# A change to a kernel

A Trainium2 kernel in raw Bass for eight cores. Each change is traced through the code before it is run; then its result is given, and at the end why.

## The inputs

From the reference program:

~~~python
kernel_name = 'mk_hybrid_d1_jaxref_r8_c9af60'
~~~

The reference program's inputs, by name, type and shape, before any split over the cores:

~~~text
L0_attn_a_hidden_states: float32 [8, 256, 128]
L0_attn_a_in_proj_w: float32 [512, 128]
L0_attn_a_conv_w: float32 [256, 1, 4]
L0_attn_a_conv_b: float32 [256]
L0_attn_a_A_log: float32 [4]
L0_attn_a_dt_w: float32 [4, 256]
L0_attn_a_dt_b: float32 [4]
L0_attn_a_B_w: float32 [256, 256]
L0_attn_a_C_w: float32 [256, 256]
L0_attn_a_D: float32 [4]
L0_attn_a_ln_w: float32 [256]
L0_attn_a_ln_b: float32 [256]
L0_attn_a_out_proj_w: float32 [128, 256]
L0_attn_b_W_DQ: float32 [64, 8]
L0_attn_b_W_UQ: float32 [8, 64]
L0_attn_b_W_DKV: float32 [128, 8]
L0_attn_b_W_UKV: float32 [16, 128]
L0_attn_b_W_QR: float32 [64, 8]
L0_attn_b_W_KR: float32 [64, 8]
L0_attn_b_W_O: float32 [8, 8]
L0_attn_b_q_norm_w: float32 [8]
L0_attn_b_k_norm_w: float32 [8]
L0_ffn_shared_w1: float32 [512, 128]
L0_ffn_shared_w2: float32 [128, 512]
L0_ffn_experts_w1: float32 [8, 512, 128]
L0_ffn_experts_w2: float32 [8, 128, 512]
L0_ffn_gate_w: float32 [8, 128]
~~~

## The kernel

This version passes the check below. Parts that the changes do not touch are left out, as marked.

~~~python
from contextlib import ExitStack
import numpy as np
import concourse.bass as bass
from concourse import mybir
F32 = mybir.dt.float32
F32R = mybir.dt.float32r
BF16 = mybir.dt.bfloat16
U32 = mybir.dt.uint32
I32 = mybir.dt.int32
ALU = mybir.AluOpType
ACT = mybir.ActivationFunctionType
AX = mybir.AxisListType
CORES = 8
P = 128
LN_EPS = 1e-5
RMS_EPS = 1.1920929e-07
MASKED = -1e30
def hybrid_kernel(nc, x, front_w, mamba_w, moe_w, latent_w, low_w, w_o_t, out):
    C, D = x.shape[1], x.shape[2]
    T = C * P
    KI, NH, TAPS = 2, 4, 4
    DI = KI * P
    HP = DI // NH
# ... lines 24 to 27 left out
    H = 16
    HD = D // H
    HG = 4
    NG = H // HG
# ... lines 32 to 37 stand in the diff
    RING = 4
    assert C == 2 and D == P and HALF == T and NE == 8
    with ExitStack() as ctx:
        def sb(name, shape, dt=F32, stack=ctx):
            return stack.enter_context(nc.sbuf_tensor(name, shape, dt))
        def sem(name):
            return ctx.enter_context(nc.semaphore(name))
        PS = ctx.enter_context(nc.psum_tensor("PS", [P, 8, 512], F32))
        X = sb("X", [P, C, D])
        ident = sb("ident", [P, 2 * P])
        ln_st = sb("ln_st", [P, C, 6])
        ln_mv = sb("ln_mv", [P, C, 2])
# ... lines 50 to 57 stand in the diff
        head_of = sb("head_of", [P, H])
        head_in = sb("head_in", [P, 2 * HG])
        w_hi = sb("w_hi", [P, 1 + NE, 2, HID], F32R)
        w_lo = sb("w_lo", [P, 1 + NE, 2, HID], F32R)
# ... lines 62 to 82 left out
        small = sb("small", [HD, NSEC * HD])
        av = sb("av", [HD, HD])
        rep8 = sb("rep8", [HD, H, HD])
        wa_rep = sb("wa_rep", [P, NSEC * HD])
        w_all = sb("w_all", [P, NSEC + 1, HG, HD])
# ... lines 88 to 115 left out
        v_half, v, nabs, vp, q, u, lg, DT_s, la, AB = (sb(f"dt_{n}", [P, C, NH], stack=mamba)
                                                       for n in ("half", "v", "nabs", "vp", "q", "u", "lg", "DT", "la", "AB"))
# ... lines 118 to 124 left out
        dec = sb("dec", [P, NH, DEC], stack=mamba)
        mix = sb("mix", [P, NH, DEC], stack=mamba)
# ... lines 127 to 133 left out
        attn = ExitStack()
        xa_t = sb("xa_t", [P, T], stack=attn)
        sq = sb("sq", [P, TILES, 2 * HG * HD], stack=attn)
        ss = sb("ss", [P, TILES, 2, HG], stack=attn)
        k1 = sb("k1", [P, TILES, HG, HD], stack=attn)
        k2 = sb("k2", [P, TILES, HG, HD], stack=attn)
        q1 = sb("q1", [P, TILES, HG, HD], stack=attn)
        q_pad = sb("q_pad", [P, TILES, HG, SLOT], stack=attn)
# ... lines 142 to 150 stand in the diff
        o_r = sb("o_r", [P, 2, C, H // 2, HD], stack=attn)
        attn.close()
        s_x = sem("s_x"); s_front = sem("s_front"); s_mw = sem("s_mw"); s_aw = sem("s_aw"); s_out = sem("s_out")
        s_raw = [sem(f"s_raw{k}") for k in range(1 + NE)]
        s_hi_a = sem("s_hi_a"); s_w_lo = sem("s_w_lo")
        s_const = sem("s_const"); s_ident = sem("s_ident"); s_rep = sem("s_rep"); s_head_in = sem("s_head_in")
        s_mv = sem("s_mv"); s_ln_lg = sem("s_ln_lg"); s_rs = sem("s_rs"); s_xn = sem("s_xn")
        s_stats = sem("s_stats"); s_x1 = sem("s_x1"); s_xb = sem("s_xb")
        s_zero = sem("s_zero"); s_xn_ps = sem("s_xn_ps"); s_xnt_a = sem("s_xnt_a"); s_xnt_d = sem("s_xnt_d")
        s_xc_ps = sem("s_xc_ps"); s_z_ps = sem("s_z_ps");
        s_tap_row = sem("s_tap_row"); s_w_tap = sem("s_w_tap"); s_tap = sem("s_tap")
        s_z = sem("s_z"); s_zt_ps = sem("s_zt_ps"); s_zt = sem("s_zt"); s_wo = sem("s_wo");
        s_skip = sem("s_skip"); s_v_ps = sem("s_v_ps")
        s_turn_w = sem("s_turn_w"); s_xs = sem("s_xs"); s_ea = sem("s_ea")
        s_nabs = sem("s_nabs"); s_u = sem("s_u"); s_lg = sem("s_lg")
        s_la = sem("s_la"); s_ab = sem("s_ab"); s_b_ps = sem("s_b_ps"); s_c_ps = sem("s_c_ps")
        s_bt = sem("s_bt"); s_ct = sem("s_ct"); s_xdt = sem("s_xdt")
        s_ab_ps = sem("s_ab_ps"); s_dec = sem("s_dec"); s_g_ps = sem("s_g_ps"); s_mix = sem("s_mix")
        s_y_ps = sem("s_y_ps"); s_yst = sem("s_yst"); s_ymv = sem("s_ymv"); s_ylg = sem("s_ylg"); s_yrs = sem("s_yrs")
        s_ob_ps = sem("s_ob_ps"); s_gated = sem("s_gated"); s_gt_ps = sem("s_gt_ps"); s_gt = sem("s_gt"); s_gt_d = sem("s_gt_d"); s_o_ps = sem("s_o_ps")
        s_ss = sem("s_ss"); s_sslg = sem("s_sslg"); s_rr = sem("s_rr")
        def pair(name):
            return [sem(f"{name}{m}") for m in range(2)]
        m_xt_ps = sem("m_xt_ps"); m_xh = pair("m_xh"); m_xl = sem("m_xl"); m_xt = pair("m_xt")
        m_lg_ps = sem("m_lg_ps"); m_lg = pair("m_lg"); m_gap = pair("m_gap"); m_th = pair("m_th")
        m_gates = pair("m_gates"); m_gates_ps = sem("m_gates_ps"); m_gates_t = pair("m_gates_t")
        m_gates_d = pair("m_gates_d"); m_gb = [pair(f"m_gb{i}_") for i in range(2)]
        m_up = pair("m_up"); m_hi = pair("m_hi"); m_lo = pair("m_lo"); m_down = pair("m_down")
        m_gated = pair("m_gated"); m_acc = pair("m_acc"); m_acc_ps = pair("m_acc_ps"); m_res = pair("m_res")
        s_aw_ps = sem("s_aw_ps"); s_small = sem("s_small"); s_qrow = sem("s_qrow"); s_small2 = sem("s_small2")
        s_wrep = sem("s_wrep"); s_wall = sem("s_wall"); s_rowk = sem("s_rowk"); s_pads = sem("s_pads")
# ... lines 182 to 202 stand in the diff
            return PS[:, n % RING, cols] if n < UNITS - 1 else h_last[:, cols]
        DOWN_BANKS = (4, 6, 7, 5)
        def down_bank(e):
            return DOWN_BANKS[e % len(DOWN_BANKS)]
# ... lines 207 to 217 left out
        def projected(bank, n):
            return PS[:, bank:bank + n, :].rearrange("p i (c n) -> p (i c) n", c=C)[:, :, 0:(NSEC + 1) * HG * HD]
# ... lines 220 to 226 left out
        def wide(t, b, n):
            return part(t, b).rearrange("p t j e -> p (t j) e").unsqueeze(2).broadcast_to((P, TILES // 2 * HG, n, HD))
        @block.sync
        def _(sp):
            sp.dma_start(X[0:P // 2, :, :], x[0:P // 2]).then_inc(s_x, 16)
# ... lines 232 to 254 left out
            for m in range(2):
# ... lines 256 to 258 left out
                for i, (e0, e1) in enumerate(((0, 2), (2, NE))):
# ... lines 260 to 263 left out
            sp.dma_start(out[:, 0, :], X[:, 0, :]).then_inc(s_out, 16)
            sp.wait_ge(s_out, 16 * C)
        @block.gpsimd
        def _(pool):
            def take_low(k, part):
                pool.wait_ge(s_hi_a, 2 * k + part + 1)
                pool.tensor_tensor(w_lo[:, k, part, :], raw[:, k, part, :], w_hi[:, k, part, :].bitcast(F32),
                                   ALU.subtract).then_inc(s_w_lo, 1)
            def constants():
                pool.memset(ident[:, :], 0.0).then_inc(s_const, 1)
                pool.wait_ge(s_const, 1)
                pool.affine_select(out=ident[:, 0:P], in_=ident[:, 0:P], compare_op=ALU.not_equal, fill=1.0,
                                   base=0, pattern=[[-1, P]], channel_multiplier=1).then_inc(s_ident, 1)
                pool.memset(head_of[:, :], 1.0).then_inc(s_const, 1)
                pool.wait_ge(s_ident, 1)
                pool.tensor_copy(rep8[:, :, :], ident[0:HD, 0:HD].unsqueeze(1).broadcast_to((HD, H, HD))).then_inc(s_rep, 1)
                pool.wait_ge(s_const, 2)
                pool.affine_select(out=head_of[:, :], in_=head_of[:, :], compare_op=ALU.is_ge, fill=0.0,
                                   base=0, pattern=[[-HD, H]], channel_multiplier=1).then_inc(s_const, 1)
                pool.wait_ge(s_const, 3)
                pool.affine_select(out=head_of[:, :], in_=head_of[:, :], compare_op=ALU.is_ge, fill=0.0,
                                   base=HD - 1, pattern=[[HD, H]], channel_multiplier=-1).then_inc(s_const, 1)
                pool.wait_ge(s_const, 4)
                pool.tensor_tensor(head_in[:, :], head_of[:, 0:2 * HG], head_of[:, 2 * HG:H], ALU.add).then_inc(s_head_in, 1)
                pool.wait_ge(s_head_in, 1)
                pool.tensor_tensor(head_in[:, 0:HG], head_in[:, 0:HG], head_in[:, HG:2 * HG], ALU.add).then_inc(s_head_in, 1)
            def masks():
                pool.iota(iota_i[:, :], pattern=[[1, NE]], base=0, channel_multiplier=0).then_inc(s_const, 1)
# ... lines 292 to 301 stand in the diff
                for k in range(KI):
                    pool.tensor_scalar(skip_d[:, k, :], ident[:, 0:P], skip_s[:, k:k + 1], None, ALU.mult).then_inc(s_skip, 1)
            def turning_weights():
# ... lines 305 to 309 left out
            def output_weights():
                pool.wait_ge(s_mw, 16)
                pool.tensor_copy(turn_w[:, :, 2 * HEAD - NH:2 * HEAD], dt_w_s).then_inc(s_turn_w, 1)
                for t, by in ((wo_b, ln_bs_s), (wo_w, ln_ws_s)):
                    for k in range(KI):
                        pool.tensor_scalar(t[:, k, :], w_out_s[:, k, :], by[:, k:k + 1], None, ALU.mult).then_inc(s_wo, 1)
            def attention_weights():
                pool.wait_ge(s_wrep, 1)
                pool.wait_ge(s_head_in, 2)
                pool.tensor_tensor(w_all[:, 0:NSEC, :, :], wa_rep[:, :].rearrange("p (s e) -> p s e", s=NSEC).unsqueeze(2)
                                   .broadcast_to((P, NSEC, HG, HD)),
                                   head_in[:, 0:HG].unsqueeze(1).unsqueeze(3).broadcast_to((P, NSEC, HG, HD)),
                                   ALU.mult).then_inc(s_wall, 1)
                pool.wait_ge(s_wall, 1)
                pool.wait_ge(s_rowk, 1)
                pool.tensor_tensor(w_all[:, NSEC, :, :], w_all[:, 1, :, :], row_k[:, :, :], ALU.mult).then_inc(s_wall, 1)
# ... lines 326 to 335 stand in the diff
                pool.wait_ge(s_khi, b + 1)
                pool.tensor_tensor(slots(k_pad, b, 2, 1).bitcast(F32R), wide(k2, b, 1), slots(k_pad, b, 0, 1),
                                   ALU.subtract).then_inc(s_klo, 1)
            def query_low(b):
# ... lines 340 to 355 stand in the diff
            mamba_weights()
            masks()
            output_weights()
            for k in range(1 + NE):
                for part in range(2):
                    take_low(k, part)
# ... lines 362 to 380 stand in the diff
                act.preload_act_table_set("natural_log_exp_and_others")
            def ln_root(n):
                for c in range(C):
# ... lines 384 to 386 left out
                    act.activation(ln_rs(n, c), ln_lg[:, c:c + 1], ACT.Exp, scale=-0.5).then_inc(s_rs, 1)
            def round_high(k, part):
                act.wait_ge(s_raw[k], 16)
                act.copy(w_hi[:, k, part, :], raw[:, k, part, :]).then_inc(s_hi_a, 1)
            def mamba_act():
                act.dma_start(X[P // 2:P, :, :], x[P // 2:P]).then_inc(s_x, 16)
# ... lines 393 to 396 left out
                act.copy(xn_t[:, TAPS - 1:TAPS - 1 + P], PS[:, 0, 0:P]).then_inc(s_xnt_a, 1)
# ... lines 398 to 407 left out
                act.activation(u[:, :, :], nabs[:, :, :], ACT.Exp).then_inc(s_u, 1)
# ... lines 409 to 411 left out
                act.activation(ea[:, :], a_log_s, ACT.Exp).then_inc(s_ea, 1)
                act.wait_ge(s_la, 1)
                act.activation(AB[:, :, :], la[:, :, :], ACT.Exp, scale=-1.0).then_inc(s_ab, 1)
# ... lines 415 to 443 left out
            def moe_act(m):
# ... lines 445 to 455 left out
                if m == 0:
                    act.wait_ge(s_aw_ps, 3)
                    act.copy(wa_rep[:, :], PS[:, 2, 0:NSEC * HD]).then_inc(s_wrep, 1)
                act.wait_ge(m_xl, m + 1)
                act.copy(xt[:, :].rearrange("p (c t) -> p c t", c=C), turned).then_inc(m_xt[m], 1)
# ... lines 461 to 468 left out
            def attn_act():
# ... lines 470 to 472 left out
                act.copy(xa_t[:, rows(0)], turned[:, 0, :]).then_inc(s_xat, 1)
# ... lines 474 to 480 left out
                def root(b):
                    act.wait_ge(s_sslg, b + 1)
                    act.activation(part(ss, b), part(ss, b), ACT.Exp, scale=-0.5).then_inc(s_rr, 1)
                def key_high(b):
                    act.wait_ge(s_k2, b + 1)
                    act.copy(slots(k_pad, b, 0, 2).bitcast(F32R), wide(k2, b, 2)).then_inc(s_khi, 1)
                def query_high(b):
                    act.wait_ge(s_q1, b + 1)
                    act.copy(slots(q_pad, b, 0, 3)[:, :, 0:3:2, :].bitcast(F32R), wide(q1, b, 2)).then_inc(s_qhi, 1)
                def value_columns(b):
# ... lines 491 to 514 stand in the diff
                value_columns(0)
                root(1)
# ... lines 517 to 552 stand in the diff
            moe_act(1)
            act.wait_ge(m_res[1], C)
            act.dma_start(out[:, 1, :], X[:, 1, :]).then_inc(s_out, 16)
        @block.tensor
        def _(pe):
            eye = ident[:, 0:P]
            def keep_clock(n, bank):
                for _ in range(n):
                    pe.matmul(PS[:, bank, :], still[:, 0:P], still[:, :], start=True, stop=True)
            def mamba_pe():
# ... lines 563 to 595 left out
                def turned_decays(half):
                    for h in (2 * half, 2 * half + 1):
                        for c in range(C):
                            at_ = (h % 2) * T + c * P
# ... lines 600 to 615 left out
                lanes = [slice(HP * i, HP * (i + 1)) for i in range(2)]
# ... lines 617 to 692 left out
            def moe_pe(m):
# ... lines 694 to 735 left out
                def logits_of_rows():
                    pe.wait_ge(m_xt[m], 1)
                    for c in range(C):
                        mm = pe.matmul(PS[:, 7, c * NE:(c + 1) * NE], xt[:, rows(c)], gate_w_s, start=True, stop=True)
# ... lines 740 to 768 left out
                for c in range(C):
                    pe.matmul(PS[:, 6 + c, 0:P], acc[:, rows(c)], eye, start=True, stop=False)
                for c in range(C):
# ... lines 772 to 778 stand in the diff
                    pe.transpose(turned[:, c, :], xn[:, c, :], eye).then_inc(s_xa_ps, 1)
                pe.wait_ge(s_wall, 2)
                for half in range(2):
# ... lines 782 to 790 stand in the diff
                    for c in range(C):
# ... lines 792 to 934 stand in the diff
                keep_clock(12, 6)
            mamba_pe()
            moe_pe(0)
# ... lines 938 to 940 left out
        def _(dve):
            def tile_stats(n, c):
                dve.bn_stats(ln_st[:, c, :], X[:, c, :]).then_inc(s_stats, 1)
                dve.wait_ge(s_stats, C * n + c + 1)
                dve.bn_aggr(ln_mv[:, c, :], ln_st[:, c, :]).then_inc(s_mv, 1)
            def normalise(n):
                for c in range(C):
                    dve.wait_ge(s_rs, C * n + c + 1)
                    dve.scalar_tensor_tensor(xn[:, c, :], X[:, c, :], ln_mv[:, c, 0:1], ln_rs(n, c).broadcast_to((P, D)),
                                             ALU.subtract, ALU.mult).then_inc(s_xn, 1)
            def convolution():
                dve.wait_ge(s_xc_ps, 1)
                dve.tensor_scalar(conv_o[:, :], PS[:, 3, 0:T], conv_w_s[:, 1, TAPS - 1:TAPS], conv_b_s[:, 1:2],
                                  ALU.mult, ALU.add).then_inc(s_tap, 1)
                for delay in range(1, TAPS):
                    dve.wait_ge(s_tap, delay)
                    dve.scalar_tensor_tensor(conv_o[:, delay:T], PS[:, 3, 0:T - delay],
                                             conv_w_s[:, 1, TAPS - 1 - delay:TAPS - delay], conv_o[:, delay:T],
                                             ALU.mult, ALU.add).then_inc(s_tap, 1)
            def step_sizes():
# ... lines 961 to 965 left out
                dve.scalar_tensor_tensor(nabs[:, :, :], v[:, :, :], -1.0, v[:, :, :], ALU.mult, ALU.min).then_inc(s_nabs, 1)
# ... lines 967 to 1064 left out
            def moe_dve(m):
# ... lines 1066 to 1145 left out
                for c in range(C):
                    dve.tensor_tensor(gy[:, NE % 2, rows(c)], gates_b[:, NE - 1, rows(c)], PS[:, down_bank(NE), rows(c)],
                                      ALU.mult).then_inc(m_gated[m], 1)
                for c in range(C):
                    dve.wait_ge(m_acc_ps[m], c + 1)
                    dve.tensor_tensor(X[:, c, :], X[:, c, :], PS[:, 6 + c, 0:P], ALU.add).then_inc(m_res[m], 1)
# ... lines 1152 to 1155 left out
            def attn_dve():
                normalise(2)
                dve.wait_ge(s_xa_ps, 2)
                dve.tensor_copy(xa_t[:, rows(1)], turned[:, 1, :]).then_inc(s_xat_d, 1)
                def mean_squares(b):
                    dve.wait_ge(s_sq, b + 1)
                    dve.tensor_reduce(part(ss, b).rearrange("p t s j -> p (t s j)"),
                                      sq[:, 4 * b:4 * b + 4, :].rearrange("p t (n e) -> p (t n) e", e=HD),
                                      AX.X, ALU.add).then_inc(s_ss, 1)
                def roots(b, s):
                    return part(ss, b)[:, :, s, :].unsqueeze(3).broadcast_to((P, TILES // 2, HG, HD))
                def keys(b):
                    dve.wait_ge(s_rr, b + 1)
                    dve.tensor_tensor(part(k1, b), section(b, NSEC), roots(b, 1), ALU.mult)
                    dve.tensor_tensor(part(q1, b), section(b, 0), roots(b, 0), ALU.mult).then_inc(s_q1, 1)
                def rotated(b):
                    dve.drain()
                    dve.tensor_tensor(part(k2, b), part(k1, b), section(b, 3), ALU.add).then_inc(s_k2, 1)
                def key_low(b):
# ... lines 1175 to 1212 stand in the diff
                    dve.wait_ge(s_or, half + 1)
                    dve.reciprocal(den[:, half], row_values(half)[:, :, :, HD]).then_inc(s_div, 1)
                def divided(half):
                    dve.wait_ge(s_div, 2 * half + 1)
                    dve.tensor_tensor(o_r[:, half], row_values(half)[:, :, :, 0:HD],
                                      den[:, half].unsqueeze(3).broadcast_to((P, C, H // 2, HD)), ALU.mult).then_inc(s_div, 1)
                def added(half):
                    dve.wait_ge(s_div, 2 * half + 2)
                    own = X[:, :, half * H // 2 * HD:(half + 1) * H // 2 * HD]
                    dve.tensor_tensor(own, own, o_r[:, half].rearrange("p c h e -> p c (h e)"), ALU.add).then_inc(s_ox, 1)
# ... lines 1223 to 1271 left out
~~~

## The check

Each version is built for the chip and then run in the instruction-level simulator with its race detector on. The run must end, and the outputs must be finite and agree with the reference within bounds. A version can fail by a data race, a semaphore race, a deadlock, NaN or inf, wrong values, a read of memory that it has not written, or a refusal by the build. The simulator fills memory that was never written with NaN and refuses most reads of bytes that still belong to an earlier tile.

## Change 1, to the kernel above

~~~diff
--- before.py
+++ after.py
@@ -32,6 +32,7 @@
     TILES = NG * C
     NSEC = 4
     SLOT = 32
+    BLOCKS = 3
     DEC = T + P
     N_LN = 4
     UNITS = 2 * (1 + NE)
@@ -50,8 +51,8 @@
         ln_lg = sb("ln_lg", [P, C])
         xn = sb("xn", [P, C, D])
         ident_b = sb("ident_b", [P, P], BF16)
-        mask_ts = sb("mask_ts", [P, 4, P], BF16)
-        mask_st = sb("mask_st", [P, 4, P], BF16)
+        mask_ts = sb("mask_ts", [P, BLOCKS, P], BF16)
+        mask_st = sb("mask_st", [P, C, P], BF16)
         still = sb("still", [P, 512], BF16)
         iota = sb("iota", [P, NE])
         iota_i = sb("iota_i", [P, NE], I32)
@@ -142,9 +143,8 @@
         k_pad = sb("k_pad", [P, TILES, HG, SLOT], stack=attn)
         v_pad = sb("v_pad", [P, TILES, HG, SLOT], stack=attn)
         q_t = sb("q_t", [P, 2, NG, T], F32R, stack=attn)
-        k_z = sb("k_z", [P, NG, HG, T], F32R, stack=attn)
-        k_t = sb("k_t", [P, NG, T], stack=attn)
-        neg_max = sb("neg_max", [P, NG, C, HG], stack=attn)
+        k_t = sb("k_t", [P, NG, T], F32R, stack=attn)
+        neg_max = sb("neg_max", [P, NG, HG, C], stack=attn)
         probs = sb("probs", [P, 3, HG, DEC], stack=attn)
         o_t = sb("o_t", [P, NG, T], stack=attn)
         den = sb("den", [P, 2, C, H // 2], stack=attn)
@@ -182,21 +182,26 @@
         s_xa_ps = sem("s_xa_ps"); s_xat = sem("s_xat"); s_xat_d = sem("s_xat_d"); s_qkvm_ps = sem("s_qkvm_ps"); s_sq = sem("s_sq")
         s_v = sem("s_v"); s_k2 = sem("s_k2"); s_q1 = sem("s_q1"); s_qhi = sem("s_qhi")
         s_qlo = sem("s_qlo"); s_khi = sem("s_khi"); s_klo = sem("s_klo"); s_kt_ps = sem("s_kt_ps"); s_qt_ps = sem("s_qt_ps")
-        s_qt = sem("s_qt"); s_kz_a = sem("s_kz_a"); s_klo_d = sem("s_klo_d"); s_kz_d = sem("s_kz_d"); s_kt1 = sem("s_kt1"); s_kt = sem("s_kt"); s_kz_p = sem("s_kz_p")
+        s_qt = sem("s_qt"); s_klo_d = sem("s_klo_d"); s_kt = sem("s_kt")
         s_seen = sem("s_seen"); s_m_ps = sem("s_m_ps"); s_max = sem("s_max")
-        s_nm = sem("s_nm"); s_q2_ps = sem("s_q2_ps"); s_q2 = sem("s_q2"); s_e_ps = sem("s_e_ps"); s_exp = sem("s_exp")
+        s_nm = sem("s_nm"); s_q2_ps = sem("s_q2_ps"); s_q2 = sem("s_q2"); s_q2_d = sem("s_q2_d"); s_e_ps = sem("s_e_ps"); s_exp = sem("s_exp")
         s_pv = sem("s_pv"); s_ot = sem("s_ot"); s_ot_d = sem("s_ot_d");
         s_ox = sem("s_ox"); s_or = sem("s_or"); s_div = sem("s_div")
         block = ctx.enter_context(nc.Block())
         EARLY = 4
         def rows(c):
             return slice(c * P, (c + 1) * P)
-        def m_banks(g):
-            return (0, 6) if g == 0 else (4, 2)
-        def e_banks(g):
-            return (0, 6) if g < NG - 1 else (4, 2)
-        def o_bank(g):
-            return 7 if g < NG - 1 else 3
+        M_BANKS = ((0, 1), (6, 7))
+        E_UNITS = (((0, 1), (2, 4)), ((2,), (5,)), ((3,), (2,)),
+                   ((0, 1), (4, 5)), ((2,), (2,)), ((3,), (4,)),
+                   ((0, 1), (2, 5)), ((2,), (4,)), ((3,), (2,)),
+                   ((0, 1), (4, 5)), ((2,), (2,)), ((3,), (4,)))
+        NU = len(E_UNITS) // NG
+        O_BANKS = (0, 1, 6, 7)
+        def strip(j):
+            return slice(SLOT * j, SLOT * (j + 1))
+        def causal(blocks):
+            return blocks.rearrange("p (k t) -> p k t", k=BLOCKS)[:, 0:BLOCKS:2, :]
         def chunks(n):
             return [slice(0, 2 * T)] if n < UNITS - 1 else [slice(0, T), slice(T, 2 * T)]
         def whole(n, cols):
@@ -292,10 +297,10 @@
                 pool.wait_ge(s_const, 5)
                 pool.wait_ge(s_zero, 3)
                 pool.tensor_copy(iota[:, :], iota_i[:, :]).then_inc(s_const, 1)
-                pool.affine_select(out=mask_ts[:, :, :], in_=mask_ts[:, :, :], compare_op=ALU.is_ge, fill=MASKED,
-                                   base=0, pattern=[[0, 4], [-1, P]], channel_multiplier=1).then_inc(s_const, 1)
+                pool.affine_select(out=mask_ts[:, 0:BLOCKS:2, :], in_=mask_ts[:, 0:BLOCKS:2, :], compare_op=ALU.is_ge, fill=MASKED,
+                                   base=0, pattern=[[0, C], [-1, P]], channel_multiplier=1).then_inc(s_const, 1)
                 pool.affine_select(out=mask_st[:, :, :], in_=mask_st[:, :, :], compare_op=ALU.is_ge, fill=MASKED,
-                                   base=0, pattern=[[0, 4], [1, P]], channel_multiplier=-1).then_inc(s_const, 1)
+                                   base=0, pattern=[[0, C], [1, P]], channel_multiplier=-1).then_inc(s_const, 1)
                 pool.tensor_copy(ident_b[:, :], ident[:, 0:P]).then_inc(s_const, 1)
             def mamba_weights():
                 pool.wait_ge(s_front, 2 * 16)
@@ -326,10 +331,9 @@
             def attention_pads():
                 pool.wait_ge(m_xt_ps, C)
                 pool.wait_ge(s_w_lo, 2 * (1 + NE))
-                pool.memset(k_z[:, :, :, :].bitcast(F32), 0.0).then_inc(s_pads, 1)
                 for pad in (q_pad, k_pad, v_pad):
                     pool.memset(pad[:, :, :, :], 0.0).then_inc(s_pads, 1)
-                pool.wait_ge(s_pads, 4)
+                pool.wait_ge(s_pads, 3)
                 pool.memset(k_pad[:, :, :, 3 * HD:3 * HD + 2], 1.0).then_inc(s_pads, 1)
                 pool.memset(v_pad[:, :, :, HD:HD + 1], 1.0).then_inc(s_pads, 1)
             def key_low(b):
@@ -340,16 +344,19 @@
                 pool.wait_ge(s_qhi, b + 1)
                 pool.tensor_tensor(slots(q_pad, b, 1, 1).bitcast(F32R), wide(q1, b, 1), slots(q_pad, b, 0, 1),
                                    ALU.subtract).then_inc(s_qlo, 1)
-            def keys_apart(g, heads_):
+            def maxima_apart(g):
+                maxima = neg_max[:, g, :, :].rearrange("p j c -> p c j")
+                nm_hi, nm_lo = (q_pad[:, C * g:C * (g + 1), :, 3 * HD + a] for a in range(2))
+                pool.wait_ge(s_max, 4 * (g + 1))
+                pool.tensor_copy(nm_hi.bitcast(F32R), maxima).then_inc(s_nm, 1)
+                pool.wait_ge(s_nm, 2 * g + 1)
+                pool.tensor_tensor(nm_lo.bitcast(F32R), maxima, nm_hi, ALU.subtract).then_inc(s_nm, 1)
+            def hide_future(u):
+                g, heads_ = u // NU, E_UNITS[u][0]
+                pool.wait_ge(s_exp, u + 1)
                 for j in heads_:
-                    lanes = slice(SLOT * j, SLOT * (j + 1))
-                    pool.tensor_copy(k_z[lanes, g, j, :], k_t[lanes, g, :]).then_inc(s_kz_p, 1)
-            def hide_future(g):
-                pairs = [[0, HG], [1, P]]
-                for c, at_ in enumerate((0, T)):
-                    pool.wait_ge(s_exp, 2 * g + c + 1)
-                    pool.affine_select(out=probs[:, g % 3, :, at_:at_ + P], in_=probs[:, g % 3, :, at_:at_ + P],
-                                       compare_op=ALU.is_ge, fill=0.0, base=0, pattern=pairs,
+                    seen = causal(probs[:, g % 3, j, :])
+                    pool.affine_select(out=seen, in_=seen, compare_op=ALU.is_ge, fill=0.0, base=0, pattern=[[0, C], [1, P]],
                                        channel_multiplier=-1).then_inc(s_seen, 1)
             constants()
             turning_weights()
@@ -362,19 +369,21 @@
                 if k == NE - 1:
                     attention_weights()
             attention_pads()
-            pool.wait_ge(s_pads, 6)
+            pool.wait_ge(s_pads, 5)
             query_low(0)
             key_low(1)
             query_low(1)
             pool.wait_ge(s_qlo, 2)
-            pool.wait_ge(s_kt1, 1)
-            keys_apart(1, (2, 3))
-            pool.wait_ge(s_kt, 1)
-            keys_apart(2, (2, 3))
-            keys_apart(3, range(HG))
-            pool.wait_ge(s_kz_p, 8)
-            for g in range(NG - 1):
-                hide_future(g)
+            maxima_apart(0)
+            maxima_apart(1)
+            hide_future(0)
+            hide_future(1)
+            maxima_apart(2)
+            hide_future(2)
+            hide_future(3)
+            maxima_apart(3)
+            for u in range(4, NU * (NG - 1)):
+                hide_future(u)
         @block.scalar
         def _(act):
             def both_logs():
@@ -491,24 +500,25 @@
                     act.wait_ge(s_k2, b + 1)
                     act.copy(part(v_pad, b)[:, :, :, 0:HD], section(b, 2)).then_inc(s_v, 1)
                 def turned_keys(g):
-                    act.wait_ge(s_kt_ps, 1)
-                    for j in range(HG // 2):
-                        lanes = slice(SLOT * j, SLOT * (j + 1))
-                        act.copy(k_z[lanes, g, j, :], PS[lanes, 4, g * T:(g + 1) * T]).then_inc(s_kz_a, 1)
+                    act.wait_ge(s_kt_ps, g + 1)
+                    act.copy(k_t[:, g, :], PS[:, (4, 7)[g], 0:T]).then_inc(s_kt, 1)
                 def turned_queries(g):
-                    act.wait_ge(s_qt_ps, 1)
-                    act.copy(q_t[:, 0, g, :], PS[:, 7, g * T:(g + 1) * T]).then_inc(s_qt, 1)
+                    act.wait_ge(s_qt_ps, g + 1)
+                    act.copy(q_t[:, 0, g, :], PS[:, (5, 6)[g], 0:T]).then_inc(s_qt, 1)
                 def queries_out(g):
                     act.wait_ge(s_q2_ps, g + 1)
                     act.copy(q_t[:, 1, g, :], PS[:, 3, 0:T]).then_inc(s_q2, 1)
-                def values_out(g):
-                    act.wait_ge(s_pv, g + 1)
-                    act.copy(o_t[:, g, :], PS[:, o_bank(g), 0:T]).then_inc(s_ot, 1)
+                def weights(u):
+                    g, (heads_, banks) = u // NU, E_UNITS[u]
+                    act.wait_ge(s_e_ps, u + 1)
+                    act.activation(probs[:, g % 3, heads_[0]:heads_[-1] + 1, :],
+                                   PS[:, banks[0]:banks[-1] + 1:max(banks[-1] - banks[0], 1), 0:DEC],
+                                   ACT.Exp).then_inc(s_exp, 1)
                 squares(0)
                 log(0)
                 root(0)
                 squares(1)
-                act.wait_ge(s_pads, 6)
+                act.wait_ge(s_pads, 5)
                 key_high(0)
                 query_high(0)
                 log(1)
@@ -517,36 +527,25 @@
                 turned_keys(0)
                 turned_queries(0)
                 turned_keys(1)
+                turned_queries(1)
                 key_high(1)
                 query_high(1)
                 value_columns(1)
-                act.wait_ge(s_kz_d, 2)
-                act.copy(k_t[P // 2:P, 1, :], PS[P // 2:P, 4, T:2 * T]).then_inc(s_kt1, 1)
-                turned_queries(1)
-                act.wait_ge(s_kt_ps, 2)
+                act.wait_ge(s_kt_ps, 3)
                 act.copy(k_t[:, 2:NG, :], PS[:, 5, :].rearrange("p (g t) -> p g t", g=2)).then_inc(s_kt, 1)
-                act.wait_ge(s_qt_ps, 2)
-                act.copy(q_t[:, 0, 2:NG, :], PS[:, 3, :].rearrange("p (g t) -> p g t", g=2)).then_inc(s_qt, 1)
-                act.wait_ge(s_kt, 1)
-                for j in range(HG // 2):
-                    lanes = slice(SLOT * j, SLOT * (j + 1))
-                    act.copy(k_z[lanes, 2, j, :], k_t[lanes, 2, :]).then_inc(s_kz_a, 1)
+                act.wait_ge(s_qt_ps, 3)
+                act.copy(q_t[:, 0, 2:NG, :], PS[:, 4, :].rearrange("p (g t) -> p g t", g=2)).then_inc(s_qt, 1)
                 queries_out(0)
                 for g in range(NG):
-                    if g >= 2:
-                        values_out(g - 2)
-                    wide_, narrow = e_banks(g)
                     if g >= 3:
                         act.wait_ge(s_pv, g - 2)
-                    act.wait_ge(s_e_ps, 2 * g + 1)
-                    act.activation(probs[:, g % 3, :, 0:T], PS[:, wide_:wide_ + 2, :].rearrange("p k (j t) -> p (k j) t", j=2),
-                                   ACT.Exp).then_inc(s_exp, 1)
+                    weights(NU * g)
+                    weights(NU * g + 1)
                     if g + 1 < NG - 1:
                         queries_out(g + 1)
-                    act.wait_ge(s_e_ps, 2 * g + 2)
-                    act.activation(probs[:, g % 3, :, T:DEC], PS[:, narrow, :].rearrange("p (j t) -> p j t", j=HG),
-                                   ACT.Exp).then_inc(s_exp, 1)
-                values_out(NG - 1)
+                    weights(NU * g + 2)
+                act.wait_ge(s_pv, NG)
+                act.copy(o_t[:, NG - 1, :], PS[:, O_BANKS[NG - 1], 0:T]).then_inc(s_ot, 1)
             mamba_act()
             moe_act(0)
             attn_act()
@@ -772,7 +771,6 @@
                     pe.wait_ge(m_gated[m], NE + c + 1)
                     pe.matmul(PS[:, 6 + c, 0:P], gy[:, NE % 2, rows(c)], eye, start=False, stop=True).then_inc(m_acc_ps[m], 1)
             def attn_pe():
-                halves = [slice(P // 2 * i, P // 2 * (i + 1)) for i in range(2)]
                 keep_clock(8, 0)
                 for c in range(C):
                     pe.wait_ge(s_xn, C * 2 + c + 1)
@@ -782,9 +780,8 @@
                     for c in range(C):
                         pe.wait_ge((s_xat, s_xat_d)[c], 1)
                         for i in (2 * half, 2 * half + 1):
-                            strip = slice(i * SLOT, (i + 1) * SLOT)
-                            mm = pe.matmul(PS[:, i, c * 2 * P:c * 2 * P + (NSEC + 1) * HG * HD], xa_t[strip, rows(c)],
-                                           w_all[strip, :, :, :].rearrange("p s j e -> p (s j e)"), start=True, stop=True)
+                            mm = pe.matmul(PS[:, i, c * 2 * P:c * 2 * P + (NSEC + 1) * HG * HD], xa_t[strip(i), rows(c)],
+                                           w_all[strip(i), :, :, :].rearrange("p s j e -> p (s j e)"), start=True, stop=True)
                     mm.then_inc(s_qkvm_ps, 1)
                 keep_clock(11, 5)
                 def turn_pad(pad, bank, at_, g):
@@ -792,143 +789,114 @@
                         mm = pe.transpose(PS[:, bank, at_ + c * P:at_ + (c + 1) * P],
                                           pad[:, C * g + c, :, :].rearrange("p j s -> p (j s)"), eye)
                     return mm
-                def first_mask(g):
-                    narrow = m_banks(g)[1]
-                    if g >= 2:
-                        pe.wait_ge(s_max, 2 * g - 1)
-                    pe.matmul(PS[:, narrow, :].rearrange("p (j t) -> p j t", j=HG), ident_b[:, :], mask_ts[:, :, :],
-                              start=True, stop=False)
-                def second_mask(g):
-                    wide = m_banks(g)[0]
-                    if g == 1:
-                        pe.wait_ge(s_kt, 1)
-                    if g >= 2:
-                        pe.wait_ge(s_max, 2 * g)
-                    for b in range(2):
-                        both = PS[:, wide + b, :].rearrange("p (j t) -> p j t", j=2)
-                        pe.matmul(both[:, :, P:T], ident_b[:, :], mask_ts[:, 0:2, :], start=True, stop=False)
-                def first_maxima(g):
-                    narrow = m_banks(g)[1]
-                    if g == 0:
-                        pe.wait_ge(s_kz_a, 2)
-                        pe.wait_ge(s_kz_d, 2)
-                    elif g == 1:
-                        pe.wait_ge(s_kz_a, 4)
-                        pe.wait_ge(s_kz_p, 2)
-                    elif g == 2:
-                        pe.wait_ge(s_kz_a, 6)
-                        pe.wait_ge(s_kz_p, 4)
-                    else:
-                        pe.wait_ge(s_kz_p, 8)
+                def maxima(g, pair):
+                    if g >= 1:
+                        pe.wait_ge(s_max, 4 * (g - 1) + 2 * (pair + 1))
+                    elif pair == 0:
+                        pe.wait_ge(s_v, 1)
+                    if g == 0 and pair == 1:
+                        pe.wait_ge(s_kt, 2)
+                        pe.wait_ge(s_qt, 2)
+                    heads_ = (2 * pair, 2 * pair + 1)
+                    banks = M_BANKS[pair]
+                    for b in banks:
+                        pe.matmul(PS[:, b, 0:DEC], ident_b[:, :], mask_ts[:, :, :].rearrange("p k t -> p (k t)"), start=True, stop=False)
+                    pe.wait_ge(s_kt, min(g, 2) + 1)
                     pe.wait_ge(s_qt, min(g, 2) + 1)
-                    pe.matmul(PS[:, narrow, :].rearrange("p (j t) -> p j t", j=HG), q_t[:, 0, g, 0:P], k_z[:, g, :, 0:P],
-                              start=False, stop=True).then_inc(s_m_ps, 1)
-                def second_maxima(g):
-                    wide = m_banks(g)[0]
-                    for c in range(C):
-                        for b in range(2):
-                            both = PS[:, wide + b, :].rearrange("p (j t) -> p j t", j=2)
-                            mm = pe.matmul(both[:, :, rows(c)], q_t[halves[b], 0, g, P:T],
-                                           k_z[halves[b], g, 2 * b:2 * b + 2, rows(c)], start=False, stop=c == C - 1)
+                    for j, b in zip(heads_, banks):
+                        pe.matmul(PS[:, b, 0:P], q_t[strip(j), 0, g, 0:P], k_t[strip(j), g, 0:P], start=False, stop=False)
+                    for j, b in zip(heads_, banks):
+                        mm = pe.matmul(PS[:, b, P:DEC], q_t[strip(j), 0, g, P:T], k_t[strip(j), g, :], start=False, stop=True)
                     mm.then_inc(s_m_ps, 1)
                 def queries_less_max(g):
                     pe.wait_ge(s_nm, 2 * (g + 1))
                     if g >= 1:
                         pe.wait_ge(s_q2, g)
                     else:
+                        pe.wait_ge(s_v, 2)
+                    turn_pad(q_pad, 3, 0, g).then_inc(s_q2_ps, 1)
+                def scores(u):
+                    g, (heads_, banks) = u // NU, E_UNITS[u]
+                    if g < NG - 1:
+                        pe.wait_ge(s_q2, g + 1)
+                    else:
+                        pe.wait_ge(s_q2_d, 1)
+                    if u >= 2:
+                        pe.wait_ge(s_exp, u - 1)
+                    else:
+                        pe.wait_ge(s_v, 2)
+                        pe.wait_ge(s_kt, 3)
                         pe.wait_ge(s_qt, 3)
-                    turn_pad(q_pad, 3, 0, g).then_inc(s_q2_ps, 1)
-                def scores(g):
-                    wide, narrow = e_banks(g)
-                    pe.wait_ge(s_q2, g + 1)
-                    if g == 0:
-                        pe.wait_ge(s_max, 2)
-                    elif g < NG - 1:
-                        pe.wait_ge(s_exp, 2 * g - 1)
-                    else:
-                        pe.wait_ge(s_max, 2 * NG)
                     masked = g == NG - 1
-                    for i in range(2):
-                        for b in range(2):
-                            mm = pe.matmul(PS[:, wide + b, i * T:(i + 1) * T], k_z[halves[b], g, 2 * b + i, 0:P],
-                                           q_t[halves[b], 1, g, :], start=i == 0, stop=not masked and i == 1)
+                    for j, b in zip(heads_, banks):
+                        pe.matmul(PS[:, b, 0:T], k_t[strip(j), g, 0:P], q_t[strip(j), 1, g, :], start=True, stop=False)
+                    for j, b in zip(heads_, banks):
+                        mm = pe.matmul(PS[:, b, T:DEC], k_t[strip(j), g, P:T], q_t[strip(j), 1, g, P:T], start=False,
+                                       stop=not masked)
                     if masked:
-                        for b in range(2):
-                            mm = pe.matmul(PS[:, wide + b, :].rearrange("p (j t) -> p j t", j=2)[:, :, 0:P], ident_b[:, :],
-                                           mask_st[:, 0:2, :], start=False, stop=True)
-                    mm.then_inc(s_e_ps, 1)
-                    if 0 < g < NG - 1:
-                        pe.wait_ge(s_exp, 2 * g)
-                    for j in range(HG):
-                        mm = pe.matmul(PS[:, narrow, j * P:(j + 1) * P], k_z[:, g, j, P:T], q_t[:, 1, g, P:T], start=j == 0,
-                                       stop=not masked and j == HG - 1)
-                    if masked:
-                        mm = pe.matmul(PS[:, narrow, :].rearrange("p (j t) -> p j t", j=HG), ident_b[:, :], mask_st[:, :, :],
-                                       start=False, stop=True)
+                        for b in banks:
+                            mm = pe.matmul(causal(PS[:, b, 0:DEC]), ident_b[:, :], mask_st[:, :, :], start=False, stop=True)
                     mm.then_inc(s_e_ps, 1)
                 def values(g):
-                    if 0 < g < NG - 1:
-                        pe.wait_ge(s_ot, g)
+                    pe.wait_ge(s_max, 4 * NG - 2 if g < 2 else 4 * NG)
+                    if g < NG - 1:
+                        pe.wait_ge(s_seen, HG * (g + 1))
+                    else:
+                        pe.wait_ge(s_exp, NU * NG)
                     for c in range(C):
-                        if g < NG - 1:
-                            pe.wait_ge(s_seen, 2 * g + c + 1)
-                        else:
-                            pe.wait_ge(s_exp, 2 * g + c + 1)
                         for j in range(HG):
-                            strip = slice(SLOT * j, SLOT * (j + 1))
-                            mm = pe.matmul(PS[strip, o_bank(g), c * P:T], v_pad[:, C * g + c, j, :],
+                            mm = pe.matmul(PS[strip(j), O_BANKS[g], c * P:T], v_pad[:, C * g + c, j, :],
                                            probs[:, g % 3, j, c * T:c * P + T], start=c == 0, stop=c == C - 1)
                     mm.then_inc(s_pv, 1)
-                def turn_keys(half):
-                    pe.wait_ge((s_klo_d, s_klo)[half], 1)
-                    turn_pad(k_pad, 4 + half, 0, 2 * half)
-                    turn_pad(k_pad, 4 + half, T, 2 * half + 1).then_inc(s_kt_ps, 1)
-                def turn_queries(half):
-                    pe.wait_ge(s_qlo, half + 1)
-                    turn_pad(q_pad, (7, 3)[half], 0, 2 * half)
-                    turn_pad(q_pad, (7, 3)[half], T, 2 * half + 1).then_inc(s_qt_ps, 1)
-                turn_keys(0)
-                turn_queries(0)
-                pe.wait_ge(s_v, 1)
-                first_mask(0)
-                second_mask(0)
-                keep_clock(2, 5)
-                first_maxima(0)
-                second_maxima(0)
-                turn_keys(1)
-                pe.wait_ge(s_v, 2)
-                turn_queries(1)
-                first_mask(1)
-                first_maxima(1)
-                second_mask(1)
-                second_maxima(1)
+                pe.wait_ge(s_klo_d, 1)
+                for g in range(2):
+                    turn_pad(k_pad, (4, 7)[g], 0, g).then_inc(s_kt_ps, 1)
+                pe.wait_ge(s_qlo, 1)
+                for g in range(2):
+                    turn_pad(q_pad, (5, 6)[g], 0, g).then_inc(s_qt_ps, 1)
+                maxima(0, 0)
+                maxima(0, 1)
+                maxima(1, 0)
+                pe.wait_ge(s_klo, 1)
+                for g in range(2, NG):
+                    mm = turn_pad(k_pad, 5, (g - 2) * T, g)
+                mm.then_inc(s_kt_ps, 1)
+                pe.wait_ge(s_qlo, 2)
+                for g in range(2, NG):
+                    mm = turn_pad(q_pad, 4, (g - 2) * T, g)
+                mm.then_inc(s_qt_ps, 1)
+                maxima(1, 1)
                 queries_less_max(0)
-                first_mask(2)
-                first_maxima(2)
+                maxima(2, 0)
                 scores(0)
-                second_mask(2)
-                second_maxima(2)
+                scores(1)
+                maxima(2, 1)
                 queries_less_max(1)
-                first_mask(3)
-                first_maxima(3)
-                scores(1)
-                second_mask(3)
-                second_maxima(3)
+                scores(2)
+                maxima(3, 0)
+                scores(3)
+                maxima(3, 1)
+                scores(4)
                 queries_less_max(2)
+                scores(5)
                 values(0)
-                scores(NG - 2)
-                queries_less_max(NG - 1)
-                values(NG - 3)
-                scores(NG - 1)
-                values(NG - 2)
-                values(NG - 1)
+                scores(6)
+                scores(7)
+                queries_less_max(3)
+                scores(8)
+                values(1)
+                scores(9)
+                scores(10)
+                values(2)
+                scores(11)
+                values(3)
                 for half in range(2):
                     for i in range(2):
                         g = 2 * half + i
-                        if g == NG - 2:
-                            pe.wait_ge(s_ot_d, 1)
+                        if g < NG - 1:
+                            pe.wait_ge(s_ot_d, g + 1)
                         else:
-                            pe.wait_ge(s_ot, min(g + 1, NG - 1))
+                            pe.wait_ge(s_ot, 1)
                         for c in range(C):
                             mm = pe.transpose(PS[:, 4 * half + c, i * P:(i + 1) * P], o_t[:, g, rows(c)], eye)
                     mm.then_inc(s_or, 1)
@@ -1175,38 +1143,31 @@
                     dve.wait_ge(s_khi, b + 1)
                     dve.tensor_tensor(slots(k_pad, b, 2, 1).bitcast(F32R), wide(k2, b, 1), slots(k_pad, b, 0, 1),
                                       ALU.subtract).then_inc(s_klo_d, 1)
-                def turned_keys(g, heads_):
-                    dve.wait_ge(s_kt_ps, 1)
-                    for j in heads_:
-                        lanes = slice(SLOT * j, SLOT * (j + 1))
-                        dve.tensor_copy(k_z[lanes, g, j, :], PS[lanes, 4, g * T:(g + 1) * T]).then_inc(s_kz_d, 1)
+                def greatest(g, pair):
+                    dve.wait_ge(s_m_ps, 2 * g + pair + 1)
+                    scored = PS[:, M_BANKS[pair][0]:M_BANKS[pair][1] + 1, 0:DEC]
+                    heads_ = slice(2 * pair, 2 * pair + 2)
+                    dve.tensor_reduce(neg_max[:, g, heads_, 0], scored[:, :, 0:P], AX.X, ALU.max, negate=True).then_inc(s_max, 1)
+                    dve.tensor_reduce(neg_max[:, g, heads_, 1], scored[:, :, P:DEC], AX.X, ALU.max, negate=True).then_inc(s_max, 1)
+                def values_out(g):
+                    dve.wait_ge(s_pv, g + 1)
+                    dve.tensor_copy(o_t[:, g, :], PS[:, O_BANKS[g], 0:T]).then_inc(s_ot_d, 1)
                 mean_squares(0)
                 keys(0)
                 rotated(0)
                 mean_squares(1)
-                dve.wait_ge(s_pads, 6)
+                dve.wait_ge(s_pads, 5)
                 key_low(0)
-                turned_keys(0, (2, 3))
                 keys(1)
                 rotated(1)
                 for g in range(NG):
-                    wide_, narrow = m_banks(g)
-                    dve.wait_ge(s_m_ps, 2 * g + 1)
-                    dve.tensor_reduce(neg_max[:, g, 0, :], PS[:, narrow, :].rearrange("p (j t) -> p j t", j=HG), AX.X, ALU.max,
-                                      negate=True).then_inc(s_max, 1)
-                    dve.wait_ge(s_m_ps, 2 * g + 2)
-                    dve.tensor_reduce(neg_max[:, g, 1, :], PS[:, wide_:wide_ + 2, :].rearrange("p k (j t) -> p (k j) t", j=2),
-                                      AX.X, ALU.max, negate=True).then_inc(s_max, 1)
-                    dve.wait_ge(s_max, 2 * (g + 1))
-                    nm_hi, nm_lo = (q_pad[:, C * g:C * (g + 1), :, 3 * HD + a] for a in range(2))
-                    dve.scalar_tensor_tensor(nm_hi.bitcast(F32R), neg_max[:, g, :, :], 1.0, neg_max[:, g, :, :],
-                                             ALU.mult, ALU.max).then_inc(s_nm, 1)
-                    dve.wait_ge(s_nm, 2 * g + 1)
-                    dve.tensor_tensor(nm_lo.bitcast(F32R), neg_max[:, g, :, :], nm_hi, ALU.subtract).then_inc(s_nm, 1)
+                    for pair in range(2):
+                        greatest(g, pair)
+                values_out(0)
                 dve.wait_ge(s_q2_ps, NG)
-                dve.tensor_copy(q_t[:, 1, NG - 1, :], PS[:, 3, 0:T]).then_inc(s_q2, 1)
-                dve.wait_ge(s_pv, NG - 1)
-                dve.tensor_copy(o_t[:, NG - 2, :], PS[:, o_bank(NG - 2), 0:T]).then_inc(s_ot_d, 1)
+                dve.tensor_copy(q_t[:, 1, NG - 1, :], PS[:, 3, 0:T]).then_inc(s_q2_d, 1)
+                values_out(1)
+                values_out(2)
                 def row_values(half):
                     return PS[:, 4 * half:4 * half + C, 0:2 * P].rearrange("p c (h e) -> p c h e", e=SLOT)
                 def sums(half):
~~~

### Trace

1. Hunks in order.
 - BLOCKS=3: `mask_ts` becomes [P,3,P] and `mask_st` [P,2,P].
 - `k_z` goes, `k_t` becomes F32R [P,NG,T], and `neg_max` becomes [P,NG,HG,C].
 - Semaphores `s_kz_*` and `s_kt1` go; `s_q2_d` comes.
 - Bank tables `M_BANKS`, `E_UNITS`, `O_BANKS` and helpers `strip`, `causal` are new.
 - Pool: masks, pads (count 5), `maxima_apart`, `hide_future(u)`.
 - ACT: turned copies from banks 4, 7, 5, 6, `weights(u)`, one final `o_t` copy.
 - PE: `maxima`, `scores(u)`, `values` and a new order; the final turns now wait on `s_ot_d`.
 - DVE: `greatest`, `values_out`, and the copy of query group 3.

2. Masks. T=256 and DEC=384, so a bank holds three 128-column blocks (1536 of 2048 bytes). In `maxima`, columns 0:P are query chunk 0 against keys 0:P, and P:DEC are chunk 1 against both key chunks. Blocks 0 and 2 are causal, and the affine_select covers `0:BLOCKS:2`. In `scores`, columns 0:T are key chunk 0 and T:DEC is key chunk 1; `causal` again picks 0 and 2, matching `mask_st` [P,2,P]. The initial fill of the masks is in lines left out. Shapes agree.

3. Pads. Three memsets bring `s_pads` to 3, the wait is 3, and two more make 5. Pool, ACT and DVE all wait for 5. Consistent.

4. First turns. Keys g=0,1 go to banks 4 and 7, queries to 5 and 6. Is bank 6 still being read from the expert stage? DVE reads PS[:,6+c] when it updates X, and LN 2 reads that X before PE's wait on `s_xn`. That closes it. ACT drains them as `s_kt` 1, 2 and `s_qt` 1, 2.

5. `maxima`. For (0,0), banks 0 and 1 held projections; `s_v`≥1 comes after ACT's read, which waited for `s_k2`, and DVE's readings of section b come before that. For (0,1), banks 6 and 7 wait for `s_kt`≥2 and `s_qt`≥2, after ACT's copies. For g=2, pair 0 the wait is `s_max`≥6, and g=1 pair 0 ends at 6. For g=3, pair 1 it is 12, the end of g=2. Each bank receives one row strip after a full-array mask matmul, so two row tiles never share a bank in one unit.

6. Second-half turns. Bank 5 for keys comes after `maxima` waited for `s_qt`, so ACT has read it. Bank 4 for queries comes after `s_kt`≥1. `scores(0)` uses banks 2 and 4 and waits for `s_v` 2, `s_kt` 3 and `s_qt` 3. Closed.

7. `scores(u)` waits `s_exp`≥u-1, so only unit u-1 may still be read. Bank sets: {2,4},{5},{2},{4,5},{2},{4},{2,5},{4},{2},{4,5},{2},{4}. Neighbours are disjoint everywhere. The ACT slice for (2,5) is 2:6:3, giving 2 and 5; for (2,4) it is 2:5:2. Probs slot 0 is reused at g=3 after `s_pv`≥1.

8. `maxima_apart`. Could Pool overwrite q_pad columns 24 and 25 before the first turn reads them? It waits `s_max`≥4(g+1), which follows matmuls that needed that turn's copy. `s_nm` is now incremented by Pool only, with a wait between the two writes, and `queries_less_max` waits 2(g+1). Even if the high part kept more bits, the shift is constant along a query row and cancels in the division.

9. Deadlock. Pool order: apart 0, 1; hide 0, 1; apart 2; hide 2, 3; apart 3; hide 4 to 8. apart(2) needs `maxima(2,1)`, which PE issues after `scores(1)` without needing hide. ACT's `queries_out(1)` sits before weights(2); PE issues `queries_less_max(1)` before `scores(2)`. `queries_less_max(2)` needs `s_nm` 6, behind hide(1), i.e. `s_exp` 2, available. `values(0)` needs `s_seen` 4: units 0 to 2 give 2+1+1. `queries_less_max(3)` needs hide(3), `s_exp` 4, already met. Group 3 needs `s_q2_d`, which DVE gives after `values_out(0)` (`s_pv` 1) and `s_q2_ps` 4, both issued before `scores(9)`. No cycle.

10. `values`. Banks 0 and 1 wait `s_max`≥14, where `greatest(3,0)` ends; banks 6 and 7 wait for 16. No reader of maxima is left in them.

11. Final turns. Code: `mm = pe.transpose(PS[:, 4 * half + c, i * P:(i + 1) * P], o_t[:, g, rows(c)], eye)` after `pe.wait_ge(s_ot_d, g + 1)` for g<3. For half 0, i=0, g=0 the wait is `s_ot_d`≥1, met by `values_out(0)`. The turns then write bank 0 (c=0) and bank 1 (c=1), columns 0:128.
 Does anything still read bank 1? `O_BANKS[1]` is 1, so DVE's `values_out(1)` reads PS[:,1,0:256] and only afterwards raises `s_ot_d` to 2. The old result banks 7 and 3 did not meet the turn banks 0, 1, 4, 5.

12. Is that read ordered by another path? DVE order: `values_out(0)`, copy with `s_q2_d`, `values_out(1)`, `values_out(2)`. PE's waits between `values(1)` and the turns are `s_q2_d`≥1 (before the read), `s_exp` up to 12 (ACT), `s_max` 16 (earlier DVE work) and `s_seen` 12 (Pool). ACT's group 3 waits on `s_e_ps` and `s_pv`; Pool's hides wait on `s_exp`. None depends on `values_out(1)` finishing. The wait for `s_ot_d`≥2 comes at i=1, after the i=0, c=1 turn has been issued. So a PE write and a DVE read of the same bytes of bank 1 are unordered; typical timing gives slack, but no semaphore does. The Trainium skill's PSUM page says PE and DVE on one bank and quadrant at once collide, and its rule is to semaphore-guard PSUM by bank and quadrant.

13. Half 1 uses banks 4 and 5; `values(3)` waited `s_exp` 12, so ACT's readings are finished. Group 3's bank 7 is not written again by these turns.

14. Weighing: masks, counts, bank rotation and liveness hold. The one fault is the turn of group 0 into bank 1, guarded by a count that covers only bank 0. A detector that judges by semaphore order should report it on every run; one that needed real overlap might not. The forecast is a data race on PSUM bank 1.

Verdict before the run: it fails with a data race (chance of passing: 14 in 100).

### Result

The version failed with a data race.

~~~text
PsumBankConflict: PSUM bank conflict (core 0): PE WRITE(PS) and the earlier DVE READ(PS) both use PSUM bank 1, partitions 0-31, and nothing orders them: the earlier instruction is DVE instruction #151 and engine PE is only synchronized with DVE instructions through #150.
Prior Instruction I-1892 : DVE TensorCopy wait:S[s_pv]>=2 out=[dt.float32@o_t_set+256:[[1024, 128], [1, 256]]] in=[dt.float32@PS_set+512:[[4096, 128], [1, 256]]]  update:S[s_ot_d]++1
Current Instruction I-1269 :  PE Matmult out=[dt.float32@PS_set+512:[[4096, 128], [1, 128]]] in=[dt.float32@ident_set:[[256, 128], [1, 128]], dt.float32@o_t_set+128:[[1024, 128], [1, 128]]] start_tensor_calc=True stop_tensor_calc=True is_transpose=True tile_size=(128, 128) tile_position=(0, 0) 
~~~

## Trying a fix

Steps 11 and 12 found it: I-1892 is `values_out(1)`, reading bank 1 after `s_pv` reaches 2, and I-1269 is group 0's turn at c=1. PE is synchronized only through DVE #150, while the read is #151. The first turn must wait for `s_ot_d` 2.

~~~diff
--- before.py
+++ after.py
@@ -895,5 +895,5 @@
                         g = 2 * half + i
                         if g < NG - 1:
-                            pe.wait_ge(s_ot_d, g + 1)
+                            pe.wait_ge(s_ot_d, max(g + 1, C))
                         else:
                             pe.wait_ge(s_ot, 1)
~~~

With C=2 the waits become 2, 2 and 3, so both copies out of banks 0 and 1 finish before the first turn. `values(1)` and the fourth query turn are issued earlier, so DVE can reach count 2 without these turns and no cycle arises. Group 2's wait still covers bank 6 before `keep_clock`, and `s_ot` covers bank 7. The remaining risk is a fault after this point or a value error that the stop hid. Chance of passing: 88 in 100.

The patched version passed the check.

The run confirms that waiting for `s_ot_d` ≥ 2 leaves no reported fault; it was not run on a chip. The patch cures the race. It gives up one overlap: group 0's turn into bank 0 now waits for the copy out of bank 1 as well. A wait for 2 before the c = 1 turn would be narrower. The printed turns of half 1 show no like slip.

## Why change 1 failed

A count that covers the operand of a write need not cover the last read of the bank that the write reuses. The rule is the PSUM page's: two engines on one bank and quadrant must be kept apart by a semaphore. Before the change `o_bank` gave 7 and 3, outside the turns' banks. By that page, a meeting on the chip would bring a collision error and, mostly, wrong data in the read.

The trace in hindsight. The forecast was right. Steps 11 and 12 decided it, and the patched version bears them out.

Step 5 needs a careful reading. It says "Each bank receives one row strip after a full-array mask matmul, so two row tiles never share a bank in one unit". The mask matmul has K = 128 and the head's matmuls K = 32, so two tile shapes do write one bank; the row tiles meant are the 32-row strips, and only one of those does.

The bank sets of step 7, the counts 6, 12, 14 and 16, and the deadlock order of step 9 hold on recount. Step 2 left the masks' first fill to unprinted lines.

To carry over. When result banks are moved so that a later stage writes several of them, check for each bank written that some wait, direct or through a chain of waits, orders the write after every other engine's last access to that bank, and not only after the operand is ready.
